# Causal squared-score attention followed by a top-1 mixture of experts

A Trainium2 kernel in raw Bass, and a series of changes to it. Each change is traced through the code, then its result is given.

The kernel handles one batch after another in a software pipeline over PERIODS. In period p, PE projects keys and values of batch p and queries of batch p + 1, scores batch p - 1, weighs values for p - 2 and projects outputs for p - 3, while routing runs once per pair of batches. PE writes the PSUM banks sc, av, p5, p6 and p7; ACT squares scores and copies projections, Pool masks scores and scatters rows by expert to HBM, and DVE takes the norm statistics, divides and routes. After the loop PE runs the expert tiles, with SP loading gathered rows and w1. Each engine runs its own list in order, and counting semaphores such as scored, squared, masked, av_done, u_ready, prefix_done and counts_read order the engines against each other.

## The inputs

The reference program's inputs, by name, type and shape:

~~~text
L0_attn_hidden_states: float32 [16, 256, 128]
L0_attn_Wq: float32 [128, 256]
L0_attn_Wk: float32 [128, 256]
L0_attn_Wv: float32 [128, 128]
L0_attn_Wo: float32 [128, 128]
L0_ffn_gate_w: float32 [128, 8]
L0_ffn_gate_b: float32 [8]
L0_ffn_w1: float32 [8, 128, 512]
L0_ffn_b1: float32 [8, 512]
L0_ffn_w2: float32 [8, 512, 128]
L0_ffn_b2: float32 [8, 128]
~~~

## The kernel

This version passes the check below. Parts that the changes do not touch are left out, as marked.

~~~python
import math
import numpy as np
import concourse.bass as bass
from concourse import mybir
from contextlib import ExitStack
def after(engine, semaphore, count):
    if not (isinstance(count, int) and count <= 0):
        engine.wait_ge(semaphore, count)
def attention_moe_kernel(nc, x, Wq, Wk, Wv, Wo, gate_w, gate_b, w1, b1, w2, b2, out):
    fp32 = mybir.dt.float32
    bf16 = mybir.dt.bfloat16
    i32 = mybir.dt.int32
    ALU = mybir.AluOpType
    ACT = mybir.ActivationFunctionType
    AX = mybir.AxisListType
    NB, L, D = x.shape
    P = 128
    NTK = L // P
    H, F, HD = 16, 16, 8
    E, _, FF = w1.shape
    FC = FF // P
    TOK = NB * L
    LN_EPS = 1e-5
    ATT_EPS = 1e-5
    TINY = 1e-30
    Q_SCALE = float(F) ** -0.5
    HG = P // F
    NG = H // HG
    STRIP = 32
    SUB = 16
    GH = P // STRIP
    CH = P // 2
    NK = L // CH
    PLACE = [(c - 1) % NK for c in range(NK)]
    MEETS = [(0, L), (0, L - CH), (CH, L - CH), (2 * CH, L - CH)]
    UNITS = [[(0, 0), (0, 3), (0, 2)], [(0, 1), (1, 1)], [(1, 0), (1, 3), (1, 2)]]
    NU = len(UNITS)
    WIDTH = [sum(MEETS[c][1] - MEETS[c][0] for _, c in unit) for unit in UNITS]
    PAIR = 2
    NP = NB // PAIR
    PT = PAIR * NTK
    DE = D + E
    VW = D // 2 + E
    ROWW = D + 3
    MEAN, FACTOR, IDCOL = D, D + 1, D + 2
    SHIFT = MEAN
    REGION = TOK + P
    PADDED = 3
    NOWHERE = TOK
    TILES = TOK // P + E - 1
    EARLY = NP - 2
    WAVE = EARLY * PT - (E - 1)
    LENGTH = (WAVE, TILES - WAVE)
    PACK, BITS = 8, 3
    WORDS = -(-max(LENGTH) // PACK)
    WIDE = WORDS * PACK
    XR, W1, Y, XW, XWT, HT = 20, 6, 10, 3, 4, 3
    BEGUN = 8
    LAG = 2
    region = nc.dram_tensor("expert_rows", (E * REGION + P, ROWW), fp32, kind="Internal").ap()
    ctx = ExitStack()
    with ctx:
        def sb(name, shape, dt=fp32):
            return ctx.enter_context(nc.sbuf_tensor(name, shape, dt))
        def sem(name):
            return ctx.enter_context(nc.semaphore(name))
# ... lines 67 to 143 left out
        sc = ctx.enter_context(nc.psum_tensor("sc", [P, GH, 512], fp32))
        av, p5, p6, p7 = [ctx.enter_context(nc.psum_tensor(n, [P, 512], fp32)) for n in ("av", "p5", "p6", "p7")]
        values_in = [bank[:, 0:NK * VW].rearrange("p (c d) -> p c d", c=NK) for bank in (av, p5)]
        projected = [bank[:, 0:NTK * DE].rearrange("p (j d) -> p j d", j=NTK) for bank in (av, p5)]
        def output_bank(b):
            return projected[0 if b < NB - TAIL else 1]
        den, rden = [p7[:, 448 + 32 * i:480 + 32 * i].rearrange("p (n r) -> p n r", r=2) for i in range(2)]
        rstd_p = p7[:, 440:440 + PAIR * NTK].rearrange("p (b j) -> p b j", b=PAIR)
        class Small:
            def __init__(self, bank, at):
                def place(*shape):
                    nonlocal at
# ... lines 156 to 169 left out
                    bank[:, at + PT * E * i:at + PT * E * (i + 1)].rearrange("p (j e) -> p j e", j=PT) for i in range(3)]
                at += 3 * PT * E
                self.taken = bank[:, at:at + 2 * PT].rearrange("p (n j) -> p n j", n=2)
                at += 2 * PT
                self.factor = bank[:, at:at + PT].rearrange("p (b j) -> p b j", b=PAIR)
        smalls = [Small(p7, 32), Small(late_small, 32)]
        def small(k):
            return smalls[0 if k < EARLY else 1]
        def counted(k):
            bank, at = (p6, 0) if k < EARLY else (p7, NTK * DE)
            return bank[:, at:at + (PT + 1) * E]
        first_k = [p5[:, 0:L], av[:, 0:L]]
        first_q = [p6[:, 0:L], av[:, L:2 * L]]
        turned, centred, gated = p7[:, 0:D], p7[:, D:DE], p7[:, DE:DE + E]
        second_half = p7[:, L:2 * L]
        gate_w_at = wv_sb[:, 0, D // 2:VW]
        up_bank = [[sc[:, 0, :], sc[:, 1, :]], [sc[:, 2, :], sc[:, 3, :]]]
        xw_bank = p6[:, :]
        down_bank = [av[:, :], p5[:, :]]
# ... lines 189 to 219 left out
        half_k_ready = [sem(f"half_k_ready{r}") for r in range(2)]
        q_ready = sem("q_ready")
        k_ready = [sem(f"k_ready{r}") for r in range(2)]
        v_done = sem("v_done")
        v_ready = sem("v_ready")
        raw_ready = sem("raw_ready")
        scored = sem("scored")
        squared = sem("squared")
        masked = sem("masked")
        av_done = sem("av_done")
        u_ready = sem("u_ready")
        den_step = sem("den_step")
        oT_ready = sem("oT_ready")
        wo_done = sem("wo_done")
        x2_ready = sem("x2_ready")
        ln2_step = sem("ln2_step")
        ln2_stats = sem("ln2_stats")
        ln2_var = sem("ln2_var")
        ln2_rstd = sem("ln2_rstd")
# ... lines 239 to 266 left out
        MOE_WEIGHTS = 3 * 16
        CORE, LATE, TAIL, LOGITS, CHOICE, SEND = 1, 2, 3, 4, 5, 6
        PERIODS = range(CORE + 1, NB - 1)
        A, B, C, Z = range(NB - 4, NB)
        LAST = NP - 1
        def values(b):
            return values_in[min(b, 1)]
        def of(p, lag):
            return p - lag if 0 <= p - lag < NB else None
        def pair_of(p, lag):
            return (p - lag) // PAIR if 0 <= p - lag < NB and (p - lag) % PAIR == 0 else None
        def ln1_count(b):
            return b + 1 if b < PAIR else b // PAIR + PAIR
# ... lines 280 to 285 left out
        def unit(b, u):
            return scores[u][b % len(scores[u])]
        def diagonal(b, u):
            if u == 1:
                return unit(b, u)[:, :, :].rearrange("p c (n t) -> p c n t", n=2)[:, :, :, 0:CH]
            return unit(b, u)[:, :, L - CH:L + 2 * CH].rearrange("p c (n t) -> p c n t", n=3)
        def not_after(own):
            return causal[:, :].unsqueeze(1).unsqueeze(1).broadcast_to(own.shape)
        def by_chunk(ap):
            return ap.rearrange("p (g n t) -> p g n t", n=NK, t=CH)
        def loaded(engine, table, most):
            return nc.values_load_multi_w_load_instructions(
                table, engines=[engine.engine], min_val=0, max_val=most,
                skip_runtime_bounds_check_because="the table's entries are clamped to that range")[1]
        def experts(engine, w):
            engine.wait_ge(table_ready[w], 1)
            words = loaded(engine, expert_i[w][0:1, :], E ** PACK - 1)
            return [(words[t // PACK] >> (BITS * (t % PACK))) & (E - 1) for t in range(LENGTH[w])]
# ... lines 304 to 312 left out
        def _(sp):
# ... lines 314 to 340 left out
            sp.dma_start(region[E * REGION:E * REGION + P, :], pad_rows[:, 0, :]).then_inc(pads_in[-1], 16)
            def load_w1(t, e):
                after(sp, up_done, t - W1 + 1)
                sp.dma_start(w1_t[t % W1][:, :], w1[bass.ds(e, 1)].rearrange("e d n -> d (e n)")
                             ).then_inc(w1_in[t % W1], 16)
            def load_rows(t, row):
                written(sp, t - XR)
                sp.dma_start(xr[t % XR][:, :], region[bass.ds(row, P), :]).then_inc(xr_in[t % XR], 16)
            e = experts(sp, 0)
            row = loaded(sp, row_i[0][0:1, 0:WAVE], E * REGION)
            for t in range(2):
                load_w1(t, e[t])
            sp.wait_ge(rows_out[0], 16 * EARLY * PT)
            for t in range(WAVE):
                load_rows(t, row[t])
                if t in (1, 2, 4, 6):
                    load_w1(t // 2 + 2, e[t // 2 + 2])
            for t in range(W1, WAVE):
                load_w1(t, e[t])
            e = e + experts(sp, 1)
            LEAD, SOME = 4, 4
            def places(t):
                t -= WAVE
                return loaded(sp, row_i[1][0:1, t:min(t + SOME, TILES - WAVE)], E * REGION)
            row = row + places(WAVE)
            for padded in pads_in:
                sp.wait_ge(padded, 16)
            sp.wait_ge(rows_out[1], 16 * (NP - EARLY) * PT)
            for t in range(WAVE, TILES):
                for n in range(WAVE if t == WAVE else t + LEAD - 1, min(t + LEAD, TILES)):
# ... lines 371 to 380 left out
        def _(act):
# ... lines 382 to 384 left out
            def square(b, u):
                act.wait_ge(scored, NU * b + u + 1)
                after(act, av_done, b - 1 if u < 2 else b)
                nc.scalar.activation(unit(b, u)[:, :, :], sc[:, :, 0:WIDTH[u]], ACT.Square,
                                     scale=Q_SCALE).then_inc(squared, 1)
            def exponent(k):
                act.wait_ge(shifted_ready, k + 1)
                after(act, onehot_ready, k)
                nc.scalar.activation(expo[:, :, :], shifted[:, :, :], ACT.Exp).then_inc(expo_ready, 1)
            def copy_xnT(b):
                act.wait_ge(tn_done, b + 1)
                after(act, v_done, b - 1)
                nc.scalar.copy(xnT[b % 2][:, :], p6[:, 0:L]).then_inc(xnT_ready, 1)
            def copy_q(b):
                act.wait_ge(q_done, b + 1)
                after(act, scored, NU * (b - 1))
                nc.scalar.copy(q_sb[b % 2][:, :], p6[:, :]).then_inc(q_ready, 1)
            def part_k(b):
                act.wait_ge(k_done, b + 1)
                after(act, scored, NU * (b - 1))
                nc.scalar.activation(k_sb[b % 2][:, :, :, 0, :], by_chunk(p5[:, :]), ACT.Copy,
                                     scale=parity[:, 0:1]).then_inc(k_ready[0], 1)
            def normalise_x(b):
                act.wait_ge(x_scaled, b // PAIR - 1)
                act.wait_ge(tn_done, b - 1)
                for j in range(NTK):
# ... lines 411 to 413 left out
            def place_v(b):
                act.wait_ge(v_done, b + 1)
                after(act, av_done, b - 1)
                for r in range(2):
                    half = slice(CH * r, CH * (r + 1))
                    ins = nc.scalar.copy(v_ext[b % 2][half, :, :, SUB * r:SUB * r + HD],
                                         values(b)[half, :, 0:D // 2].rearrange("p c (x d) -> p c x d", d=HD))
                ins.then_inc(v_ready, 1)
            def half_keys(h, done, ready):
                act.wait_ge(done, 1)
# ... lines 424 to 461 left out
            act.wait_ge(b1_done, 1)
            nc.scalar.copy(b1_sb[:, :], p6[:, 0:E * FC]).then_inc(b1_ready, 1)
            part_k(Z)
            square(C, 1)
# ... lines 466 to 507 left out
        def _(pool):
# ... lines 509 to 512 left out
            nc.gpsimd.iota(parity_i[:, :], pattern=[[0, 1]], base=0, channel_multiplier=1).then_inc(pool_step, 1)
            pool.wait_ge(pool_step, 1)
            nc.gpsimd.affine_select(out=ident[:, :], in_=ident[:, :], compare_op=ALU.not_equal, fill=1.0,
                                    base=0, pattern=[[-1, P]], channel_multiplier=1).then_inc(pool_step, 1)
            nc.gpsimd.affine_select(out=triangle[:, :], in_=triangle[:, :], compare_op=ALU.is_ge, fill=0.0,
                                    base=0, pattern=[[1, P]], channel_multiplier=-1).then_inc(pool_step, 1)
            nc.gpsimd.memset(before[:, :], 1.0)
            nc.gpsimd.memset(ties[:, :, :], -TINY)
            nc.gpsimd.memset(base[:, :], -float(REGION))
            nc.gpsimd.iota(number1_i[:, :], pattern=[[1, E]], base=1, channel_multiplier=0)
            nc.gpsimd.iota(tile_i[:, :], pattern=[[1, WIDE]], base=0, channel_multiplier=0).then_inc(pool_step, 1)
            def mask(b, u):
                pool.wait_ge(squared, NU * b + u + 1)
                own = diagonal(b, u)
                nc.gpsimd.tensor_tensor(own, own, not_after(own), ALU.mult).then_inc(masked, 1)
            def norm1_root(b, at):
                n = ln1_count(b)
                pool.wait_ge(ln1_stats, ln1_stats_count(at.stop - 1))
                nc.gpsimd.tensor_scalar_add(ve1[:, at, :], mv1[:, at, :, 1], LN_EPS).then_inc(ln1_var, 1)
                pool.wait_ge(ln1_var, n)
                nc.gpsimd.tensor_tensor(rstd1[:, at, :], ve1[:, at, :], minus_half[:, 0:at.stop - at.start, :],
                                        ALU.pow).then_inc(ln1_rstd, 1)
            def norm2_root(k):
                pool.wait_ge(ln2_stats, PAIR * k + PAIR)
                nc.gpsimd.tensor_scalar_add(of_pair(ve2, k), of_pair(rows, k)[:, :, :, FACTOR],
                                            LN_EPS).then_inc(ln2_var, 1)
                pool.wait_ge(ln2_var, k + 1)
                nc.gpsimd.tensor_tensor(of_pair(rstd2, k), of_pair(ve2, k), minus_half[:, :, :],
                                        ALU.pow).then_inc(ln2_rstd, 1)
            def scatter(b, parts=range(NTK)):
                pool.wait_ge(slots_ready, b // PAIR + 1)
                if b % PAIR == 0 and 0 in parts:
                    reach = [min(-(-PT * P * k // (PADDED * P)), REGION // (PADDED * P)) for k in (b // PAIR, b // PAIR + 1)]
                    for i in range(*reach):
                        pool.wait_ge(pads_in[i], 16)
                for j in parts:
                    nc.gpsimd.indirect_dma_start(
                        out=region, out_offset=bass.IndirectOffsetOnAxis(ap=slot_i[:, b, j:j + 1], axis=0),
                        in_=rows[:, b, j, :], in_offset=None).then_inc(rows_out[b // (PAIR * EARLY)], 16)
            norm1_root(0, slice(0, 1))
            nc.gpsimd.memset(v_ext[0][:, :, :, :], 0.0).then_inc(v_blank, 1)
            norm1_root(1, slice(1, 2))
            norm1_root(PAIR, slice(PAIR, 2 * PAIR))
            nc.gpsimd.memset(v_ext[1][:, :, :, :], 0.0).then_inc(v_blank, 1)
            pool.wait_ge(pool_step, 4)
            nc.gpsimd.affine_select(out=before[:, :], in_=before[:, :], compare_op=ALU.is_gt, fill=0.0,
                                    base=0, pattern=[[1, P]], channel_multiplier=-1)
# ... lines 560 to 562 left out
            nc.gpsimd.tensor_copy(tile_no[:, :], tile_i[:, :])
            pool.wait_ge(causal_made, 1)
            mask(0, 0)
            nc.gpsimd.memset(pad_rows[:, :, :], 0.0)
            nc.gpsimd.iota(rows[:, :, 0, IDCOL].bitcast(i32), pattern=[[L, NB]], base=CH, channel_multiplier=1)
            nc.gpsimd.iota(rows[0:CH, :, 1, IDCOL].bitcast(i32), pattern=[[L, NB]], base=L - CH,
                           channel_multiplier=1).then_inc(pool_step, 1)
            pool.wait_ge(pool_step, 5)
            nc.gpsimd.iota(rows[CH:P, :, 1, IDCOL].bitcast(i32), pattern=[[L, NB]], base=0,
                           channel_multiplier=1).then_inc(pool_step, 1)
            pool.wait_ge(pool_step, 6)
            nc.gpsimd.memset(pad_rows[:, :, IDCOL].bitcast(i32), NOWHERE).then_inc(pool_const, 1)
            mask(0, 1)
            norm1_root(2 * PAIR, slice(2 * PAIR, 3 * PAIR))
            mask(0, 2)
            def early_y(t, e):
                pool.wait_ge(xr_in[t % XR], 16)
                written(pool, t - Y)
                nc.gpsimd.tensor_tensor(y_sb[t % Y][:, :], xr[t % XR][:, 0:D], b2_sb[:, bass.ds(e * D, D)],
                                        ALU.add).then_inc(y_early, 1)
            def send_result(t):
                pool.wait_ge(y_ready, t + 1)
                nc.gpsimd.indirect_dma_start(
                    out=out.rearrange("b l d -> (b l) d"),
                    out_offset=bass.IndirectOffsetOnAxis(ap=xr[t % XR][:, IDCOL:IDCOL + 1].bitcast(i32), axis=0),
                    in_=y_sb[t % Y][:, :], in_offset=None,
                    bounds_check=TOK - 1, oob_is_err=False).then_inc(y_out[t % Y], 16)
            for p in PERIODS:
                core, send, logits = of(p, CORE), of(p, SEND), pair_of(p, LOGITS)
                if pair_of(p, -2) is not None and p > PAIR:
                    norm1_root(p + 2, slice(p + 2, p + 2 + PAIR))
                mask(core, 0)
                if logits is not None:
                    norm2_root(logits)
                mask(core, 1)
                if send is not None:
                    scatter(send)
                mask(core, 2)
            scatter(NB - 7, [0])
            mask(C, 0)
            scatter(NB - 7, [1])
            mask(C, 1)
            scatter(NB - 6, [0])
            mask(C, 2)
            scatter(NB - 6, [1])
            scatter(NB - 5)
            for u in range(NU):
                mask(Z, u)
            norm2_root(LAST - 1)
            e = experts(pool, 0)
            for t in range(3):
                early_y(t, e[t])
            norm2_root(LAST)
            for t in range(TILES):
                if t + 3 < BEGUN:
                    early_y(t + 3, e[t + 3])
                if t in (3, 5):
# ... lines 620 to 623 left out
        def _(dve):
# ... lines 625 to 659 left out
            def norm1_scales(b):
                dve.wait_ge(ln1_rstd, ln1_count(b))
                at = slice(b, b + PAIR)
                nc.vector.tensor_copy(rstd_p, rstd1[:, at, :]).then_inc(ln1_copied, 1)
                dve.wait_ge(ln1_copied, b // PAIR - 1)
                nc.vector.scalar_tensor_tensor(out=shift1[:, at, :], in0=mv1[:, at, :, 0], scalar=-1.0, in1=rstd_p,
                                               op0=ALU.mult, op1=ALU.mult).then_inc(x_scaled, 1)
                nc.vector.tensor_tensor(std1[:, at, :], ve1[:, at, :], rstd_p, ALU.mult)
            def part_k(b):
                dve.wait_ge(k_ready[0], b + 1)
                after(dve, scored, NU * (b - 1))
                nc.vector.tensor_scalar(k_sb[b % 2][:, :, :, 1, :], by_chunk(p5[:, :]), parity[:, 1:2], None,
                                        ALU.mult).then_inc(k_ready[1], 1)
            def half_keys(h, taken, ready):
                dve.wait_ge(taken, 1)
                nc.vector.tensor_scalar(k_sb[0][:, h:h + 1, :, 1, :], by_chunk(first_k[h]), parity[:, 1:2], None,
                                        ALU.mult).then_inc(ready, 1)
            def half_queries(h, done, ready):
                dve.wait_ge(done, 1)
                nc.vector.tensor_copy(q_sb[0][:, h * L:(h + 1) * L], first_q[h]).then_inc(ready, 1)
            def gate_x(b):
                dve.wait_ge(v_ready, b + 1)
                for r in range(2):
                    half = slice(CH * r, CH * (r + 1))
                    ins = nc.vector.tensor_tensor(raw_x[half, b, :, :], values(b)[half, r::2, D // 2:VW],
                                                  std1[half, b, :].unsqueeze(2).broadcast_to([CH, NTK, E]), ALU.mult)
                ins.then_inc(raw_ready, 1)
            def spread(b):
                dve.wait_ge(av_done, b + 1)
                nc.vector.transpose(u_sb[:, :, :, :, :].rearrange("p n g r w -> p g n (r w)"),
                                    av[:, :].rearrange("p (g n w) -> p g n w", g=NG, w=STRIP)).then_inc(u_ready, 1)
            def divide(b):
                dve.wait_ge(u_ready, b + 1)
                heads = u_sb[:, :, :, :, :].rearrange("p n g r w -> p (n g) r w")
                nc.vector.tensor_scalar_add(den, heads[:, :, :, HD], ATT_EPS).then_inc(den_step, 1)
                dve.wait_ge(den_step, 3 * b + 1)
                nc.vector.reciprocal(rden, den).then_inc(den_step, 1)
                dve.wait_ge(den_step, 3 * b + 2)
                nc.vector.tensor_tensor(o_sb[:, :, :, :, :].rearrange("p n g r d -> p (n g) r d"), heads[:, :, :, 0:HD],
                                        rden.unsqueeze(3).broadcast_to([P, NG * L // STRIP, 2, HD]),
                                        ALU.mult).then_inc(den_step, 1)
                dve.wait_ge(den_step, 3 * b + 3)
                after(dve, wo_done, b)
                nc.vector.transpose(oT[:, :], o_sb[:, :, :, :, :].rearrange("p n g r d -> p (n g r d)")).then_inc(oT_ready, 1)
            def residual(b):
                dve.wait_ge(wo_done, b + 1)
                nc.vector.tensor_tensor(rows[:, b, :, 0:D], output_bank(b)[:, :, 0:D], rows[:, b, :, 0:D], ALU.add)
                dve.wait_ge(raw_ready, b + 1)
                nc.vector.tensor_tensor(small(b // PAIR).raw[b // PAIR % 2][:, b % PAIR, :, :], output_bank(b)[:, :, D:DE], raw_x[:, b, :, :],
                                        ALU.add).then_inc(x2_ready, 1)
            def norm2_stats(b):
                dve.wait_ge(x2_ready, b + 1)
                for j in range(NTK):
                    ins = nc.vector.bn_stats(stats2[:, b, j, :], rows[:, b, j, 0:D])
                ins.then_inc(ln2_step, 1)
                dve.wait_ge(ln2_step, b + 1)
                for j in range(NTK):
                    ins = nc.vector.bn_aggr(rows[:, b, j, MEAN:FACTOR + 1], stats2[:, b, j, :])
                ins.then_inc(ln2_stats, 1)
# ... lines 719 to 738 left out
            def route_ahead(k):
                def then(n, ins):
                    logits_then(k, n, ins)
                t = small(k)
                then(4, nc.vector.tensor_tensor(t.gap, t.logit.unsqueeze(2).broadcast_to([P, PT, E, E]),
                                                logit_s[:, :, :].unsqueeze(3).broadcast_to([P, PT, E, E]), ALU.subtract))
                then(5, nc.vector.tensor_tensor(ahead[:, :, :, :], t.gap,
                                                ties[:, :, :].unsqueeze(1).broadcast_to([P, PT, E, E]), ALU.is_ge))
            def route_best(k):
                def then(n, ins):
                    logits_then(k, n, ins)
                then(6, nc.vector.reduce_sum(small(k).rank, ahead[:, :, :, :], AX.X))
                then(7, nc.vector.scalar_tensor_tensor(out=best[:, :, :], in0=small(k).rank, scalar=1.5,
                                                       in1=shared(number1[:, :]), op0=ALU.is_lt, op1=ALU.mult))
# ... lines 753 to 755 left out
            def route_sum(k):
                def then(n, ins):
                    choice_then(k, n, ins)
                dve.wait_ge(expo_ready, k + 1)
                then(1, nc.vector.reduce_sum(esum[:, :], expo[:, :, :], AX.X))
                then(2, nc.vector.reciprocal(small(k).rsum, esum[:, :]))
            def route_score(k):
                def then(n, ins):
                    choice_then(k, n, ins)
                t = small(k)
                then(3, nc.vector.tensor_tensor(t.score, expo[:, :, :], wide(t.rsum), ALU.mult))
                then(4, nc.vector.scalar_tensor_tensor(out=t.key, in0=t.score, scalar=0.0,
                                                       in1=best[:, :, :], op0=ALU.is_gt, op1=ALU.mult))
                then(5, nc.vector.reduce_max(chosen[:, :], t.key, AX.X))
            def route_onehot(k):
                after(dve, prefix_done, k)
                nc.vector.tensor_tensor(onehot[:, PT:2 * PT, :], small(k).key, wide(chosen[:, :]),
                                        ALU.is_equal).then_inc(onehot_ready, 1)
                dve.wait_ge(onehot_ready, k + 1)
                nc.vector.tensor_tensor(picked[:, 0, :, :], onehot[:, PT:2 * PT, :], small(k).score, ALU.mult)
            def route_place(k):
                dve.wait_ge(prefix_done, k + 1)
                nc.vector.tensor_tensor(small(k).place, counted(k)[:, 0:PT * E].rearrange("p (j e) -> p j e", j=PT),
                                        shared(base[:, :]), ALU.add).then_inc(place_step, 1)
                dve.wait_ge(place_step, 4 * k + 1)
                nc.vector.tensor_tensor(base[:, :], base[:, :], counted(k)[:, PT * E:(PT + 1) * E],
                                        ALU.add).then_inc(counts_read, 1)
# ... lines 783 to 785 left out
            def route_taken(k):
                def then(n, ins):
                    place_then(k, n, ins)
                then(2, nc.vector.tensor_tensor(picked[:, 1, :, :], onehot[:, PT:2 * PT, :], small(k).place, ALU.mult))
                then(3, nc.vector.reduce_sum(small(k).taken, picked[:, :, :, :], AX.X))
            def route_rows(k):
                def then(n, ins):
                    place_then(k, n, ins)
                factor = small(k).factor
                then(4, nc.vector.tensor_tensor(factor, small(k).taken[:, 0, :].rearrange("p (b j) -> p b j", b=PAIR),
                                                of_pair(rstd2, k), ALU.mult))
                nc.vector.scalar_tensor_tensor(out=of_pair(rows, k)[:, :, :, SHIFT], in0=of_pair(rows, k)[:, :, :, MEAN],
                                               scalar=-1.0, in1=factor, op0=ALU.mult, op1=ALU.mult)
                nc.vector.tensor_copy(of_pair(rows, k)[:, :, :, FACTOR], factor)
                nc.vector.scalar_tensor_tensor(out=flat(of_pair(slot_i, k)), in0=chosen[:, :], scalar=float(REGION),
                                               in1=small(k).taken[:, 1, :], op0=ALU.mult, op1=ALU.add).then_inc(slots_ready, 1)
# ... lines 802 to 840 left out
            def tiles_passed(parts):
                step, cum, tile_e, skipped = parts[1], parts[2], parts[4], parts[5]
                tabled(nc.vector.tensor_tensor(passed[:, :, :], tile_no[:, :].unsqueeze(2).broadcast_to([1, WIDE, E]),
                                               over_tiles(cum), ALU.is_ge))
                nc.vector.reduce_sum(tile_e, passed[:, :, :], AX.X)
                tabled(nc.vector.tensor_tensor(skipped, passed[:, :, :], over_tiles(step), ALU.mult))
            def tiles_packed(parts):
                tile_e, skipped, skip, weighted = parts[4:8]
                nc.vector.reduce_sum(skip, skipped, AX.X)
                tabled(nc.vector.scalar_tensor_tensor(
                    out=weighted, in0=tile_e.rearrange("p (n k) -> p n k", n=WORDS), scalar=float(E - 1),
                    in1=powers[:, :].unsqueeze(1).broadcast_to([1, WORDS, PACK]), op0=ALU.min, op1=ALU.mult))
            def table_done(parts, w, at):
                skip, weighted, packed, t_row = parts[6:10]
                nc.vector.reduce_sum(packed, weighted, AX.X)
                tabled(nc.vector.tensor_tensor(t_row, skip, at[:, :], ALU.add))
                nc.vector.tensor_scalar(row_i[w][:, :], t_row, float(E * REGION), None, ALU.min)
                nc.vector.tensor_copy(expert_i[w][:, :], packed).then_inc(table_ready[w], 1)
# ... lines 859 to 876 left out
            dve.wait_ge(gate_step, 2)
            nc.vector.tensor_copy(xnT[1][:, :], second_half).then_inc(xnT_ready, 1)
            nc.vector.tensor_copy(woT[:, :], turned).then_inc(gate_made, 1)
            half_keys(1, k_ready[0], k_ready[1])
# ... lines 881 to 886 left out
            dve.wait_ge(gate_step, 3)
            nc.vector.tensor_copy(wo_sb[:, D:DE], gated).then_inc(gate_made, 1)
            part_k(1)
            dve.wait_ge(q_done, 2)
            nc.vector.tensor_copy(q_sb[1][:, :], p6[:, :]).then_inc(q_ready, 1)
            norm1_stats((4, 5), ln1_count(4))
            gate_x(0)
# ... lines 894 to 897 left out
            nc.vector.memset(onehot[:, :, :], 0.0)
            dve.wait_ge(pool_step, 6)
            nc.vector.tensor_scalar(upto[:, :, :], ties[0:1, :, :].rearrange("p a b -> p b a"), 0.0, None, ALU.is_gt)
            nc.vector.tensor_scalar(tile_row[:, :], tile_i[:, :], float(P), None, ALU.mult)
            first, second = table_parts(p6), table_parts(p7)
            for p in PERIODS:
                new, core, late, tail, nxt = of(p, 0), of(p, CORE), of(p, LATE), of(p, TAIL), of(p, -1)
                logits, choice = pair_of(p, LOGITS), pair_of(p, CHOICE)
                gate_x(core)
                if tail is not None:
                    residual(tail)
                    norm2_stats(tail)
                if new is not None:
                    part_k(new)
                if pair_of(p, -2) is not None:
                    norm1_scales(p + 2)
                if p + 4 < NB:
                    norm1_stats((p + 4,), ln1_stats_count(p + 4))
                if choice is not None:
                    route_sum(choice)
                    route_score(choice)
                    route_onehot(choice)
                    route_place(choice)
                if late is not None:
                    spread(late)
                    divide(late)
                if choice is not None:
                    route_taken(choice)
                    route_rows(choice)
                if logits is not None:
                    if logits == 0:
                        dve.wait_ge(bias_in, 16)
                    route_logits(logits)
                    route_ahead(logits)
                    route_best(logits)
            gate_x(C)
            residual(A)
            norm2_stats(A)
            part_k(Z)
            route_sum(LAST - 2)
            route_score(LAST - 2)
            route_onehot(LAST - 2)
            route_place(LAST - 2)
            route_taken(LAST - 2)
            route_rows(LAST - 2)
            spread(B)
            divide(B)
            gate_x(Z)
            first_counts(first)
            tiles_before(first)
            tiles_passed(first)
            tiles_packed(first)
            table_done(first, 0, tile_row)
            residual(B)
            norm2_stats(B)
            spread(C)
            divide(C)
            first_left(first)
            residual(C)
            norm2_stats(C)
            e = experts(dve, 0)
            spread(Z)
            divide(Z)
            def relu_high(t, e):
                dve.wait_ge(up_done, t + 1)
                after(dve, down_done, t - HT + 1)
                for c in range(FC // 2, FC):
                    at = (c - FC // 2) * P
                    ins = nc.vector.tensor_scalar(hT[t % HT][:, c * P:(c + 1) * P], up_bank[t % 2][1][:, at:at + P],
                                                  b1_sb[:, bass.ds(e * FC + c, 1)], 0.0, ALU.add, ALU.max)
                ins.then_inc(hT_high, 1)
            def begin_y(t, e):
                if t < WAVE:
# ... lines 971 to 1034 left out
        def _(pe):
            def mm(o, l, r, start=True, stop=True):
                return nc.tensor.matmul(o, lhsT=l, rhs=r, start=start, stop=stop)
            def transpose(o, i):
                return nc.tensor.transpose(o, i, ident[:, :])
            def pieces(u):
                at = 0
                for g, c in UNITS[u]:
                    lo, hi = MEETS[c]
                    yield g, c, lo, hi, slice(at, at + hi - lo)
                    at += hi - lo
            def score(b, u):
                if b == 0 and u == 0:
                    pe.wait_ge(half_q_ready, 1)
                    pe.wait_ge(half_k_ready[0], 1)
                    pe.wait_ge(half_k_ready[1], 1)
                if u == (1 if b == 0 else 0):
                    pe.wait_ge(q_ready, b + 1)
                    pe.wait_ge(k_ready[0], b + 1)
                    pe.wait_ge(k_ready[1], b + 1)
                after(pe, squared, NU * b + u)
                for g, c, lo, hi, at in pieces(u):
                    for n in range(GH):
                        strip = slice(STRIP * n, STRIP * (n + 1))
                        last = mm(sc[:, n, at], k_sb[b % 2][strip, g, PLACE[c], :, :].rearrange("p r t -> p (r t)"),
                                  q_sb[b % 2][strip, g * L + lo:g * L + hi])
                last.then_inc(scored, 1)
            def weigh_piece(b, u, g, c, lo, hi, at):
                for n in range(GH):
                    ins = mm(av[STRIP * n:STRIP * (n + 1), g * L + lo:g * L + hi],
                             v_ext[b % 2][:, PLACE[c], GH * g + n, :], unit(b, u)[:, n, at], start=c == 0, stop=c == 1)
                return ins
            both = list(pieces(1))
            def weigh_first(b):
                pe.wait_ge(v_ready, b + 1)
                if b == 0:
                    pe.wait_ge(raw_ready, 1)
                after(pe, u_ready, b)
                after(pe, x2_ready, min(b, NB - TAIL))
                pe.wait_ge(masked, NU * b + 1)
                for piece in pieces(0):
                    weigh_piece(b, 0, *piece)
                pe.wait_ge(masked, NU * b + 2)
                weigh_piece(b, 1, *both[0])
            def weigh_second(b):
                pe.wait_ge(masked, NU * b + 3)
                for piece in pieces(2):
                    weigh_piece(b, 2, *piece)
                weigh_piece(b, 1, *both[1]).then_inc(av_done, 1)
            def transpose_xn(b, out):
                pe.wait_ge(xn_ready, b + 1)
                for j in range(NTK):
                    last = transpose(out[:, j * P:(j + 1) * P], xn[b % 2][:, j, :])
                last.then_inc(tn_done, 1)
            def project_q(b):
                pe.wait_ge(xnT_ready, b + 1)
                if b == PAIR:
                    pe.wait_ge(q_ready, b)
                after(pe, counts_read, (b - 1 - CHOICE) // PAIR + 1)
                for g in range(NG):
                    last = mm(p6[:, g * L:(g + 1) * L], wq_sb[:, g * P:(g + 1) * P], xnT[b % 2][:, :])
                last.then_inc(q_done, 1)
            def project_k(b):
                if b == 1:
                    pe.wait_ge(xnT_ready, b + 1)
                    pe.wait_ge(half_k_ready[1], 1)
                else:
                    pe.wait_ge(raw_ready, b)
# ... lines 1103 to 1107 left out
            def project_v(b):
                pe.wait_ge(k_ready[1], b + 1)
                if b == 0:
                    pe.wait_ge(q_ready, 1)
                    pe.wait_ge(gate_made, 1)
                    pe.wait_ge(wv_in, 16)
                for c in range(NK):
                    for r in range(2):
                        last = mm(values(b)[CH * r:CH * (r + 1), c, :], xnT[b % 2][:, c * CH:(c + 1) * CH], wv_sb[:, r, :])
                last.then_inc(v_done, 1)
            def project_o(b):
                pe.wait_ge(oT_ready, b + 1)
                after(pe, x2_ready, b)
                if b >= NB - TAIL:
                    pe.wait_ge(raw_ready, NB)
                if b == 0:
                    pe.wait_ge(gate_made, 3)
                for j in range(NTK):
                    last = mm(output_bank(b)[:, j, :], oT[:, j * P:(j + 1) * P], wo_sb[:, :])
                last.then_inc(wo_done, 1)
            def prefix(k):
                pe.wait_ge(onehot_ready, k + 1)
                if k < EARLY:
                    pe.wait_ge(xnT_ready, min(PAIR * k + CHOICE + 2, NB))
                    pe.wait_ge(q_ready, min(PAIR * k + CHOICE + 1, NB))
                if k == EARLY - 1:
                    pe.wait_ge(b1_ready, 1)
                mm(counted(k), before[:, :], onehot[:, PT:2 * PT + 1, :], stop=False)
                for n in range(1, PT + 1):
                    last = mm(counted(k), ones[:, :], onehot[:, PT - n:2 * PT + 1 - n, :], start=False, stop=n == PT)
                last.then_inc(prefix_done, 1)
            def centre_gate():
                pe.wait_ge(gate_in, 16)
                mm(centred, centre[:, :], gw_sb[:, :]).then_inc(gate_step, 1)
            def turn_output():
                pe.wait_ge(wo_in, 16)
                pe.wait_ge(gate_made, 1)
                transpose(turned, wo_sb[:, 0:D]).then_inc(gate_step, 1)
            def gate_output():
                pe.wait_ge(gate_made, 2)
                mm(gated, woT[:, :], gate_w_at).then_inc(gate_step, 1)
            def stay_busy(n, bank):
                for _ in range(n):
                    mm(bank, ones[:, :], ones[:, :].unsqueeze(1).broadcast_to([P, 4, P]))
# ... lines 1152 to 1158 left out
            pe.wait_ge(wk_in, 16)
            pe.wait_ge(xnT_ready, 1)
            project_half(first_k[0], wk_sb, 0, half_k)
            pe.wait_ge(wq_in, 16)
# ... lines 1163 to 1178 left out
            for p in PERIODS:
# ... lines 1180 to 1183 left out
                    project_o(tail)
                if nxt is not None:
                    pe.wait_ge(q_ready, nxt)
                    transpose_xn(nxt, p6)
                if new is not None:
                    project_k(new)
                score(core, 1)
                weigh_first(late)
                weigh_second(late)
                if choice is not None:
                    prefix(choice)
                score(core, 2)
                if new is not None:
                    project_v(new)
                if nxt is not None:
                    project_q(nxt)
            score(C, 0)
            project_o(A)
            pe.wait_ge(moe_w, MOE_WEIGHTS)
            pe.wait_ge(q_ready, NB)
            nc.tensor.transpose(p6[:, 0:E * FC], b1_rows[:, :], ident[0:E * FC, 0:E * FC]).then_inc(b1_done, 1)
            project_k(Z)
            score(C, 1)
            weigh_first(B)
            weigh_second(B)
            prefix(LAST - 2)
            score(C, 2)
            project_v(Z)
            weigh_first(C)
            score(Z, 0)
            project_o(B)
            weigh_second(C)
            score(Z, 1)
            score(Z, 2)
            weigh_first(Z)
            project_o(C)
            weigh_second(Z)
            def transpose_xw(t):
                pe.wait_ge(xw_ready, t + 1)
                after(pe, xwT_ready, t)
                transpose(xw_bank[:, 0:P], xw[t % XW][:, :]).then_inc(xwt_done, 1)
            def go_up(t):
                pe.wait_ge(w1_in[t % W1], 16 * (t // W1 + 1))
                pe.wait_ge(xwT_ready, t + 1)
                if t == 0:
                    pe.wait_ge(squared, NU * NB)
                after(pe, hT_low, t - 1)
                after(pe, hT_high, halves(t - 1))
# ... lines 1232 to 1236 left out
            def go_down(t, e):
# ... lines 1238 to 1240 left out
                if t == 0:
                    pe.wait_ge(u_ready, NB)
                if t == 1:
                    pe.wait_ge(x2_ready, NB)
# ... lines 1245 to 1249 left out
            pe.wait_ge(left_ready, 1)
            transpose_xw(0)
            transpose_xw(1)
            for t in range(TILES):
                go_up(t)
                if t == WAVE:
                    e = e + experts(pe, 1)
                if t == 1:
                    project_o(Z)
                if t + 2 < TILES:
                    transpose_xw(t + 2)
                if t == 4:
                    prefix(LAST - 1)
                if t >= LAG:
                    go_down(t - LAG, e[t - LAG])
                if t == 7:
                    prefix(LAST)
            for t in range(TILES - LAG, TILES):
                go_down(t, e[t])
_INS = ['L0_attn_hidden_states', 'L0_attn_Wq', 'L0_attn_Wk', 'L0_attn_Wv', 'L0_attn_Wo', 'L0_ffn_gate_w',
        'L0_ffn_gate_b', 'L0_ffn_w1', 'L0_ffn_b1', 'L0_ffn_w2', 'L0_ffn_b2']
def kernel(**inputs):
    import numpy as _np
    import concourse.bacc as _bacc
    from concourse import mybir as _mybir
# ... lines 1275 to 1278 left out
    D, H, HD, GH = 128, 16, 8, 4
# ... lines 1280 to 1282 left out
    for name in _INS:
        a = _np.ascontiguousarray(laid[name])
        arrays[f"in_{name}"] = a
        args.append(nc.dram_tensor(f"in_{name}", a.shape, _mybir.dt.from_np(a.dtype), kind="ExternalInput").ap())
    shape = inputs[_INS[0]].shape
    args.append(nc.dram_tensor("out_0", shape, _mybir.dt.float32, kind="ExternalOutput").ap())
# ... lines 1289 to 1292 left out
~~~

## The check

Each version is built for the chip and then run in the instruction-level simulator with its race detector on. The run must end, and the outputs must be finite and agree with the reference within bounds. A version can fail by a data race (a PSUM bank conflict among them), a semaphore race, a deadlock, NaN or inf, wrong values, a read of memory that it has not written, or a refusal by the build. The simulator fills memory that was never written with NaN and refuses most reads of bytes that still belong to an earlier tile.

## Change 1, to the kernel above

~~~diff
--- before.py
+++ after.py
@@ -1127,10 +1127,10 @@
                 last.then_inc(wo_done, 1)
             def prefix(k):
                 pe.wait_ge(onehot_ready, k + 1)
-                if k < EARLY:
-                    pe.wait_ge(xnT_ready, min(PAIR * k + CHOICE + 2, NB))
-                    pe.wait_ge(q_ready, min(PAIR * k + CHOICE + 1, NB))
+                if k < EARLY - 1:
+                    pe.wait_ge(u_ready, PAIR * k + CHOICE - LATE + 1)
                 if k == EARLY - 1:
+                    pe.wait_ge(q_ready, NB)
                     pe.wait_ge(b1_ready, 1)
                 mm(counted(k), before[:, :], onehot[:, PT:2 * PT + 1, :], stop=False)
                 for n in range(1, PT + 1):
~~~

In prefix, the change replaces the waits on xnT_ready and q_ready by one on u_ready for pairs below EARLY - 1, and keeps a q_ready wait for pair EARLY - 1. Two things are to be checked: whether p6 has been read by copy_xnT before prefix writes counted(k) there, and whether spread can raise u_ready to the awaited count without first needing prefix_done of that same pair.

In period p = 2k + 5, PE issues `transpose_xn(nxt, p6)` and later `prefix(choice)`, whose `counted(k)` starts at column 0 of p6. ACT's `copy_xnT(nxt)` reads `p6[:, 0:L]` and raises xnT_ready to 2k + 7, the count that the removed line awaited. u_ready comes from DVE's `spread`, after it has read av. So prefix itself no longer names the reader of p6, which may be a fault, but it concerns matmuls that must first be issued.

Take k = 0, p = 5. The new wait asks u_ready for 0 + 5 - 2 + 1 = 4. Each `spread` adds one, and spread(0) to spread(2) have given 3. The fourth is spread(3), with late = 3 in this same period. DVE's loop reaches `route_place(choice)` before `spread(late)`, and route_place(0) opens with `dve.wait_ge(prefix_done, k + 1)`, a count of 1.

PE holds prefix(0) until spread(3); DVE holds spread(3) behind route_place(0); route_place(0) needs prefix_done 1 from prefix(0). prefix_done stays 0 and u_ready stays 3, so the circle closes before prefix writes p6.

Verdict: it deadlocks.

Result: the version deadlocked.

~~~text
DeadlockException: Deadlock detected!
simulate(): machine quiescent with 55 timeline(s) still parked — deadlock:
  core 0 I-2409: parked on SemWait { wait: SyncWait { sync_type: semaphore, id: 166, ant_name: Some("squared"), wait_mode: sem_ge_imm, wait_value: Some(15), wait_reg: None }, receive_overhead_ns: 35 }
  core 0 I-2411: parked on DeviceAcquire { device: Engine { engine: Pool, component: WAIT_STAGE }, role: OTHER, parts: DeviceParts { mask: 65535, mode: 0 } }
  core 0 I-2413: parked on DeviceAcquire { device: Engine { engine: Pool, component: WAIT_STAGE }, role: OTHER, parts: DeviceParts { mask: 65535, mode: 0 } }
  core 0 I-2415: parked on DeviceAcquire { device: Engine { engine: Pool, component: WAIT_STAGE }, role: OTHER, parts: DeviceParts { mask: 65535, mode: 0 } }
[cut]
~~~

## Change 2, to the kernel above

~~~diff
--- before.py
+++ after.py
@@ -176,7 +176,7 @@
         def small(k):
             return smalls[0 if k < EARLY else 1]
         def counted(k):
-            bank, at = (p6, 0) if k < EARLY else (p7, NTK * DE)
+            bank, at = (av, NTK * DE) if k < EARLY - 1 else (p6, 0) if k < EARLY else (p7, NTK * DE)
             return bank[:, at:at + (PT + 1) * E]
         first_k = [p5[:, 0:L], av[:, 0:L]]
         first_q = [p6[:, 0:L], av[:, L:2 * L]]
@@ -904,6 +904,8 @@
                 new, core, late, tail, nxt = of(p, 0), of(p, CORE), of(p, LATE), of(p, TAIL), of(p, -1)
                 logits, choice = pair_of(p, LOGITS), pair_of(p, CHOICE)
                 gate_x(core)
+                if choice is not None:
+                    route_best(choice)
                 if tail is not None:
                     residual(tail)
                     norm2_stats(tail)
@@ -917,11 +919,11 @@
                     route_sum(choice)
                     route_score(choice)
                     route_onehot(choice)
-                    route_place(choice)
                 if late is not None:
                     spread(late)
                     divide(late)
                 if choice is not None:
+                    route_place(choice)
                     route_taken(choice)
                     route_rows(choice)
                 if logits is not None:
@@ -929,8 +931,8 @@
                         dve.wait_ge(bias_in, 16)
                     route_logits(logits)
                     route_ahead(logits)
-                    route_best(logits)
             gate_x(C)
+            route_best(LAST - 2)
             residual(A)
             norm2_stats(A)
             part_k(Z)
@@ -1048,7 +1050,7 @@
                     pe.wait_ge(half_q_ready, 1)
                     pe.wait_ge(half_k_ready[0], 1)
                     pe.wait_ge(half_k_ready[1], 1)
-                if u == (1 if b == 0 else 0):
+                if b < PAIR and u == 1 - b:
                     pe.wait_ge(q_ready, b + 1)
                     pe.wait_ge(k_ready[0], b + 1)
                     pe.wait_ge(k_ready[1], b + 1)
@@ -1118,6 +1120,7 @@
             def project_o(b):
                 pe.wait_ge(oT_ready, b + 1)
                 after(pe, x2_ready, b)
+                after(pe, counts_read, min((b + TAIL - 1 - CHOICE) // PAIR + 1, EARLY - 1))
                 if b >= NB - TAIL:
                     pe.wait_ge(raw_ready, NB)
                 if b == 0:
@@ -1127,10 +1130,10 @@
                 last.then_inc(wo_done, 1)
             def prefix(k):
                 pe.wait_ge(onehot_ready, k + 1)
-                if k < EARLY:
-                    pe.wait_ge(xnT_ready, min(PAIR * k + CHOICE + 2, NB))
-                    pe.wait_ge(q_ready, min(PAIR * k + CHOICE + 1, NB))
+                if k < EARLY - 1:
+                    pe.wait_ge(u_ready, PAIR * k + CHOICE - LATE + 1)
                 if k == EARLY - 1:
+                    pe.wait_ge(q_ready, NB)
                     pe.wait_ge(b1_ready, 1)
                 mm(counted(k), before[:, :], onehot[:, PT:2 * PT + 1, :], stop=False)
                 for n in range(1, PT + 1):
@@ -1190,11 +1193,11 @@
                 score(core, 1)
                 weigh_first(late)
                 weigh_second(late)
-                if choice is not None:
-                    prefix(choice)
                 score(core, 2)
                 if new is not None:
                     project_v(new)
+                if choice is not None:
+                    prefix(choice)
                 if nxt is not None:
                     project_q(nxt)
             score(C, 0)
~~~

The change moves most pairs' counts from p6 to av, issues prefix, route_place and route_best later, and trims the waits in score. Two things are to be checked: whether the counts in av stay intact from prefix until route_place has read them, despite project_o and weigh_first, and whether earlier waits on PE already cover q_sb and k_sb for every score without its own q_ready and k_ready waits.

Pair k < EARLY - 1 is counted in period 2k + 5. `prefix` awaits u_ready 2k + 4, raised when spread(2k + 3) has read av. The next av writer, project_o(2k + 3), waits for counts_read (2k + 3 + 3 - 1 - 5) // 2 + 1 = k + 1, raised by route_place(k)'s last read. weigh_first(2k + 4) follows it on PE, where matmuls start in program order (the Trainium skill, "TensorE: Matmul & The Clock Gate"). project_q(2k + 6) awaits k + 1 too, just behind prefix(k). On DVE, spread(2k + 3) needs weigh_second(2k + 3), and divide needs wo_done 2k + 3 from project_o(2k + 2). Both stand ahead of prefix(k), so route_place is reached and the counts stay intact.

For b >= 2, period b holds `pe.wait_ge(q_ready, nxt)` with nxt = b + 1, and project_v(b) awaits `k_ready[1]` b + 1, which part_k raises only after `k_ready[0]` b + 1. Batch b is scored later. For Z, `pe.wait_ge(q_ready, NB)` and project_v(Z) precede score(Z, 0). Every operand is covered. route_best(k) still precedes route_score(k).

Verdict: it passes the check.

Result: the version passed the check.

## Change 3, on top of change 2

~~~diff
--- before.py
+++ after.py
@@ -904,8 +904,6 @@
                 new, core, late, tail, nxt = of(p, 0), of(p, CORE), of(p, LATE), of(p, TAIL), of(p, -1)
                 logits, choice = pair_of(p, LOGITS), pair_of(p, CHOICE)
                 gate_x(core)
-                if choice is not None:
-                    route_best(choice)
                 if tail is not None:
                     residual(tail)
                     norm2_stats(tail)
@@ -923,7 +921,6 @@
                     spread(late)
                     divide(late)
                 if choice is not None:
-                    route_place(choice)
                     route_taken(choice)
                     route_rows(choice)
                 if logits is not None:
~~~

The change removes the calls route_best(choice) and route_place(choice) from the DVE loop over PERIODS, leaving the calls for LAST - 2 after it. Two things are to be checked: whether best holds each pair's own ranking when route_score reads it, and whether counts_read still reaches the counts that project_q and project_o wait for.

In period 4 logits is 0, and DVE runs route_logits(0) and route_ahead(0), which fills `ahead`. In period 5 choice is 0, and DVE reaches route_sum(0) and then route_score(0). Its fourth step computes `t.key` with `in1=best[:, :, :]`. The line that fills best is step 7 of route_best, `out=best` being computed there as `nc.vector.scalar_tensor_tensor(out=best[:, :, :], ...`. The loop's call of it is gone, and `route_best(LAST - 2)` comes only after the loop. Pair 0's ranking never reaches best, so route_score(0) reads bytes that have not been written.

counts_read is raised by route_place(k). In period 5 project_q(6) awaits (6 - 1 - 5) // 2 + 1 = 1, while the remaining `route_place(LAST - 2)` stands after the loop. PE would stop there too, a second fault.

It comes later. project_q(6) stands behind prefix(0), which needs onehot_ready 1, and DVE raises that in route_onehot(0), behind route_score(0). The read of best is therefore met first, and it already breaks the version.

Verdict: it reads memory that it has not written, or goes out of bounds.

Result: the version read memory that it had not written, or went out of bounds.

~~~text
RuntimeError: Attempt to read data for sbuf tensor best (id: 78) accessed memory that's uninitialized
~~~

## Change 4, to the kernel above

~~~diff
--- before.py
+++ after.py
@@ -226,6 +226,7 @@
         scored = sem("scored")
         squared = sem("squared")
         masked = sem("masked")
+        masked_last = sem("masked_last")
         av_done = sem("av_done")
         u_ready = sem("u_ready")
         den_step = sem("den_step")
@@ -348,13 +349,13 @@
                 sp.dma_start(xr[t % XR][:, :], region[bass.ds(row, P), :]).then_inc(xr_in[t % XR], 16)
             e = experts(sp, 0)
             row = loaded(sp, row_i[0][0:1, 0:WAVE], E * REGION)
-            for t in range(2):
-                load_w1(t, e[t])
+            load_w1(0, e[0])
             sp.wait_ge(rows_out[0], 16 * EARLY * PT)
             for t in range(WAVE):
                 load_rows(t, row[t])
-                if t in (1, 2, 4, 6):
-                    load_w1(t // 2 + 2, e[t // 2 + 2])
+                if t in (1, 2, 3, 5, 7):
+                    n = t if t < 3 else t // 2 + 2
+                    load_w1(n, e[n])
             for t in range(W1, WAVE):
                 load_w1(t, e[t])
             e = e + experts(sp, 1)
@@ -606,8 +607,7 @@
             mask(C, 2)
             scatter(NB - 6, [1])
             scatter(NB - 5)
-            for u in range(NU):
-                mask(Z, u)
+            mask(Z, 1)
             norm2_root(LAST - 1)
             e = experts(pool, 0)
             for t in range(3):
@@ -948,16 +948,22 @@
             tiles_passed(first)
             tiles_packed(first)
             table_done(first, 0, tile_row)
+            def mask_last(u):
+                dve.wait_ge(squared, NU * Z + u + 1)
+                own = diagonal(Z, u)
+                nc.vector.tensor_tensor(own, own, not_after(own), ALU.mult).then_inc(masked_last, 1)
             residual(B)
+            spread(C)
+            mask_last(0)
+            divide(C)
+            mask_last(2)
             norm2_stats(B)
-            spread(C)
-            divide(C)
             first_left(first)
             residual(C)
-            norm2_stats(C)
             e = experts(dve, 0)
             spread(Z)
             divide(Z)
+            norm2_stats(C)
             def relu_high(t, e):
                 dve.wait_ge(up_done, t + 1)
                 after(dve, down_done, t - HT + 1)
@@ -1065,6 +1071,19 @@
                              v_ext[b % 2][:, PLACE[c], GH * g + n, :], unit(b, u)[:, n, at], start=c == 0, stop=c == 1)
                 return ins
             both = list(pieces(1))
+            def weigh_last():
+                pe.wait_ge(v_ready, NB)
+                pe.wait_ge(u_ready, Z)
+                pe.wait_ge(masked_last, 1)
+                for piece in pieces(0):
+                    weigh_piece(Z, 0, *piece)
+                pe.wait_ge(masked, NU * Z + 1)
+                weigh_piece(Z, 1, *both[0])
+                project_o(C)
+                pe.wait_ge(masked_last, 2)
+                for piece in pieces(2):
+                    weigh_piece(Z, 2, *piece)
+                weigh_piece(Z, 1, *both[1]).then_inc(av_done, 1)
             def weigh_first(b):
                 pe.wait_ge(v_ready, b + 1)
                 if b == 0:
@@ -1215,9 +1234,7 @@
             weigh_second(C)
             score(Z, 1)
             score(Z, 2)
-            weigh_first(Z)
-            project_o(C)
-            weigh_second(Z)
+            weigh_last()
             def transpose_xw(t):
                 pe.wait_ge(xw_ready, t + 1)
                 after(pe, xwT_ready, t)
~~~

The change moves two of batch Z's three masks from Pool to DVE under masked_last, adds weigh_last, and reorders the closing DVE work and the first w1 loads. Two things are to be checked: whether the masked and masked_last counts in weigh_last cover every unit it reads, and whether DVE's order through mask_last, divide(C) and residual(C) never waits on PE work queued behind a DVE signal still to come.

Pool masks three units for each batch up to C, so masked stands at NU * Z; `mask(Z, 1)` lifts it to NU * Z + 1. DVE's mask_last(0) and mask_last(2) lift masked_last to 1 and 2 in that order. weigh_last reads unit 0 after masked_last 1, `both[0]` of unit 1 after masked NU * Z + 1, and unit 2 after masked_last 2; `both[1]` is unit 1 again. All three units are covered. The dropped x2_ready count, NB - TAIL, was already awaited by weigh_first(C).

On DVE, residual(B) and divide(C) need project_o(B), spread(C) needs weigh_second(C), and the two masks need squares whose scored counts end with score(Z, 2). PE issues all of these ahead of weigh_last. weigh_last then needs u_ready Z from spread(C) and masked_last 1, and project_o(C) needs oT_ready from divide(C) and x2_ready C from residual(B). DVE sends all four before residual(C), which awaits project_o(C). spread(Z) follows masked_last 2. No wait points backwards. SP still loads w1 tiles 0 to 5 once each.

Verdict: it passes the check.

Result: the version passed the check.

## Change 5, to the kernel above

~~~diff
--- before.py
+++ after.py
@@ -521,6 +521,8 @@
             nc.gpsimd.memset(base[:, :], -float(REGION))
             nc.gpsimd.iota(number1_i[:, :], pattern=[[1, E]], base=1, channel_multiplier=0)
             nc.gpsimd.iota(tile_i[:, :], pattern=[[1, WIDE]], base=0, channel_multiplier=0).then_inc(pool_step, 1)
+            def behind_scores(b, u):
+                pool.wait_ge(scored, NU * b + u + 1)
             def mask(b, u):
                 pool.wait_ge(squared, NU * b + u + 1)
                 own = diagonal(b, u)
@@ -592,10 +594,19 @@
                 if pair_of(p, -2) is not None and p > PAIR:
                     norm1_root(p + 2, slice(p + 2, p + 2 + PAIR))
                 mask(core, 0)
+                spaced = send is not None and send > 0
+                if spaced:
+                    scatter(send, [0])
                 if logits is not None:
                     norm2_root(logits)
-                mask(core, 1)
-                if send is not None:
+                if logits is None or not spaced:
+                    mask(core, 1)
+                if spaced:
+                    behind_scores(core, 2)
+                    scatter(send, [1])
+                    if logits is not None:
+                        mask(core, 1)
+                elif send is not None:
                     scatter(send)
                 mask(core, 2)
             scatter(NB - 7, [0])
@@ -917,11 +928,11 @@
                     route_sum(choice)
                     route_score(choice)
                     route_onehot(choice)
-                    route_place(choice)
                 if late is not None:
                     spread(late)
                     divide(late)
                 if choice is not None:
+                    route_place(choice)
                     route_taken(choice)
                     route_rows(choice)
                 if logits is not None:
~~~

The change splits Pool's scatters around a wait on scored, sometimes delaying mask(core, 1), and moves route_place(choice) behind divide(late) on DVE. Two things are to be checked: whether score(core, 2) can be reached without the masks that Pool issues after behind_scores, and whether the counts in p6 survive until the later route_place, with project_q's counts_read wait still satisfiable.

behind_scores(core, 2) awaits scored NU * core + 3. Ahead of score(core, 2), PE passes weigh_second(late), which needs masked NU * late + 3 = NU * core, from Pool's previous trip. score(core, 2) also awaits squared NU * core + 2, and `square` names scored and av_done, not masked. A choice needs odd p and logits need even p. So mask(core, 1) is delayed only in periods without prefix, and norm2_root(logits) still precedes the wait. In odd periods prefix stands ahead of score(core, 2) too, but the counts that it awaits come from DVE and ACT. The masks of core serve weigh_first(core) and weigh_second(core) one period later, so Pool's wait ends.

prefix(k) writes p6 in period 2k + 5, after xnT_ready 2k + 7 and q_ready 2k + 6 show earlier contents copied. Behind it, score writes sc and project_v writes p5. project_q(2k + 6) is next to write p6 and awaits counts_read (2k + 6 - 1 - 5) // 2 + 1 = k + 1, given by route_place(k). Now ahead of that call on DVE, spread(2k + 3) needs weigh_second(2k + 3), and divide needs wo_done 2k + 3 from project_o(2k + 2). Both precede prefix(k) on PE. The counts survive and the wait is satisfiable.

Verdict: it passes the check.

Result: the version passed the check.
